# A change to a kernel

A Trainium2 kernel in Tile. Each change is traced through the code before it is run; then its result is given, and at the end why.

## The inputs

From the reference program:

~~~python
kernel_name = 'mk_gnn_resnorm_d2_gnn_r32_e9f945'
~~~

The reference program's inputs, by name, type and shape:

~~~text
x: float32 [3125, 128]
src: int32 [100000]
dst: int32 [100000]
edge_attr_16: float32 [100000, 16]
edge_weight: float32 [100000]
node_vec1: float32 [3125, 1]
L0_gnn_w_enc: float32 [128, 128]
L0_gnn_b_enc: float32 [128]
L0_gnn_g_enc: float32 [128]
L0_gnn_be_enc: float32 [128]
L0_gnn_w_time: float32 [32, 1]
L0_gnn_b_time: float32 [32]
L0_gnn_g_time: float32 [32]
L0_gnn_be_time: float32 [32]
L0_gnn_wm: float32 [2, 160, 320]
L0_gnn_bm: float32 [2, 160]
L0_gnn_gm: float32 [2, 160]
L0_gnn_bem: float32 [2, 160]
L0_gnn_wu: float32 [2, 160, 320]
L0_gnn_bu: float32 [2, 160]
L0_gnn_gu: float32 [2, 160]
L0_gnn_beu: float32 [2, 160]
L0_gnn_wg: float32 [2, 1, 160]
L0_gnn_bg: float32 [2, 1]
L0_gnn_w_out: float32 [128, 160]
L0_gnn_b_out: float32 [128]
L1_gnn_Wl: float32 [3, 128, 128]
L1_gnn_bl: float32 [3, 128]
L1_gnn_Wr: float32 [3, 128, 128]
L1_gnn_br: float32 [3, 128]
L1_gnn_We: float32 [3, 16, 128]
L1_gnn_att_w: float32 [3, 4, 32]
L1_gnn_bias: float32 [3, 128]
L1_gnn_gamma: float32 [3, 128]
L1_gnn_beta: float32 [3, 128]
L1_gnn_Wf: float32 [128, 128]
L1_gnn_bf: float32 [128]
~~~

## The kernel

This version passes the check below. Parts that the changes do not touch are left out, as marked.

~~~python
from contextlib import ExitStack, contextmanager
import numpy as np
import concourse.bass as bass
import concourse.tile as tile
from concourse import mybir
from concourse._compat import with_exitstack
F32 = mybir.dt.float32
BF = mybir.dt.bfloat16
I32 = mybir.dt.int32
AF = mybir.ActivationFunctionType
OP = mybir.AluOpType
AX = mybir.AxisListType
ET = mybir.EngineType
ds = bass.ds
N = 3125
K = 25
KD = K + 1
P = 125
ND = KD * P
E = 100000
EP = E + 128
J = 806
JM = 798
G = 6
NG, NGM = (J + G - 1) // G, JM // G
NHG, NHM = (J + 2) // 3, JM // 3
NB = 7
H = 128
D = 160
TD = 32
NH = 4
CH = 32
W1 = H + NH
SB = 3 * D
CG = 3
T = CG * G
AH0, AH1 = 8, 4
NEG = -1.0e30
PAD = 200.0
def chunk_times(chunks):
    end = 6 * (chunks[-1][1] + 1)
    b, at, pace = [], {}, {}
# ... lines 43 to 49 stand in the diff
            if g - 1 in at:
# ... lines 51 to 57 stand in the diff
TAIL = [(NGM, NG - 1)]
TAKES = [(1, 3, 9, 11), (1, 3, 9, 11, 17, 19), (1,)]
BANKS = (2, 2, 1)
def spaced(wanted, row, gap):
    starts = []
    for w in wanted:
        s = max(w, starts[-1] + gap if starts else 0)
        while any(sum(s + h - o in TAKES[row] for o in starts) >= BANKS[row] for h in TAKES[row]):
            s += 1
        starts.append(s)
    return starts
def points(summed, row):
    wanted, n = [], 0
    for d in range(K):
        tiles = min(JM, JM * ((d + 1) / K) ** 0.5 + 3)
        while summed(n) < tiles:
            n += 1
        wanted.append(n)
        if d in (10, 18):
            wanted.append(n + 4)
    starts = spaced(wanted, row, 1 if row == 2 else 5)
    return [(s, summed(s)) for s in starts]
ADDS = sorted(chunk_times(CHUNKS)[3].values())
POINTS = [points(lambda n: min(JM, 3 * (n - 3)), r) for r in range(2)]
POINTS.append(points(lambda n: sum(t < 6 * n for t in ADDS), 2))
def point_bounds():
    a = np.full((128, 3), -1.0, np.float32)
    for r, pts in enumerate(POINTS):
        assert len(pts) <= 128
        a[128 - len(pts):, r] = [j for _, j in pts]
    return a
V0 = [("b_enc", 128), ("g_enc", 128), ("be_enc", 128),
      ("w_time", 32), ("b_time", 32), ("g_time", 32), ("be_time", 32)]
for _l in range(2):
    V0 += [(f"{n}{_l}", D) for n in ("gm", "bem", "gu", "beu")]
NVB = sum(n for _, n in V0)
for _l in range(2):
    V0 += [(f"{n}{_l}", D) for n in ("bm", "bu")]
V0 += [("bg", 2), ("b_out", 128)]
V1 = []
for _i in range(3):
    V1 += [(f"{n}{_i}", 128) for n in ("bl", "br", "att")]
V1 += [("bf", 128)]
def offsets(v):
    o, d = 0, {}
    for n, s in v:
        d[n] = (o, s)
        o += s
    return d, o
O0, NV0 = offsets(V0)
O1, NV1 = offsets(V1)
def rows_bcast(ap, parts, offset, n):
    return bass.AP(tensor=ap.tensor, offset=ap.offset + offset, ap=[[0, parts], [1, n]])
@with_exitstack
def gnn_kernel(ctx: ExitStack, tc: tile.TileContext, x, src, dst, wgt, attr, nodev, bounds,
               vec0, vec1, cols1, w_enc, wm, wu, wg, w_out, wlr, we, wf, out):
    nc = tc.nc
    V, S, PE, PO = nc.vector, nc.scalar, nc.tensor, nc.gpsimd
    cp = ctx.enter_context(tc.tile_pool(name="consts", bufs=1))
    ctx.enter_context(tc.manual_schedule())
    cur = {}
    class Scratch:
        def tile(self, *a, **k):
            return cur["pool"].tile(*a, **k)
    @contextmanager
    def scratch(name):
        with tc.tile_pool(name=name, bufs=2, reuse_waits="tile") as p:
            old, cur["pool"] = cur.get("pool"), p
            yield p
            cur["pool"] = old
    sw = Scratch()
    def psum(name):
        return tc.tile_pool(name=name, bufs=1, space=bass.MemoryType.PSUM)
    def C(name, shape, dt=F32, pool=None):
        return (pool or cp).tile(shape, dt, name=name)
    def Dr(name, shape, dt=F32):
        return tc.dram_tile(shape, dt, name=name)
    tabA = [Dr(f"tabA{i}", [ND, D]) for i in range(2)]
    tabL = [Dr(f"tabL{i}", [ND, W1]) for i in range(3)]
    attr_slot = Dr("attr_slot", [NB * 128, 2048])
    at_d = Dr("at_d", [NG, 96, G * 128], BF)
    relrow = Dr("relrow", [NB * 128, 128], BF)
# ... lines 140 to 205 left out
    wl = [C(f"wl{i}", [128, 2, W1]) for i in range(3)]
    we6 = [C(f"we6_{i}", [96, W1], BF) for i in range(3)]
    blr = [C(f"blr{i}", [128, 2, W1]) for i in range(3)]
# ... lines 209 to 219 left out
    idf = C("idf", [128, 128])
    V.tensor_scalar(idf, io, pc, None, op0=OP.is_equal)
    idb = C("idb", [128, 128], BF)
    V.tensor_copy(idb, idf)
    ones = C("ones", [128, 128])
    V.memset(ones, 1.0)
    onesb = C("onesb", [128, 1], BF)
# ... lines 227 to 230 left out
    ac1 = acc.rearrange("p k f -> p (k f)")[:, :KD * W1].rearrange("p (k f) -> p k f", f=W1)
    b3 = C("b3", [P, KD * SB], BF)
    b31v = b3.rearrange("p (k s) -> p k s", s=SB)[:, :, :3 * W1].rearrange("p k (q f) -> p k q f", q=3)
# ... lines 234 to 237 left out
    b30 = [b3, uo[:P].bitcast(BF)]
# ... lines 239 to 253 left out
    def ks(g):
        return list(range(3 * g, min(K, 3 * g + 3)))
# ... lines 256 to 260 left out
    def kreg(engine, j):
        j4 = j & ~3
        if regs.get(engine, (None, None))[0] != j4:
            b, c = divmod(j4, 128)
            regs[engine] = (j4, load_regs(engine, kt[b:b + 1, c:c + min(4, J - j4)], K - 1))
# ... lines 266 to 305 left out
    junk = C("junk", [P, 800], BF, pool=pw)
# ... lines 307 to 348 left out
    def branches(*pair):
# ... lines 350 to 352 left out
        def yes():
            with g as br:
                box.append(br)
# ... lines 356 to 361 left out
    def pre_tiles():
# ... lines 363 to 366 left out
        V.tensor_scalar(dg, idf[:K, :K], nlc, None, op0=OP.mult)
# ... lines 368 to 402 left out
        PE.transpose(pp[0:NB, 64:192], kso[:, 0], idf)
# ... lines 404 to 420 left out
    def pre_points():
# ... lines 422 to 425 left out
        PE.transpose(pp[0:3, 64:192], cnt, idf)
# ... lines 427 to 435 left out
    def pre_block(b):
# ... lines 437 to 443 left out
        relb = pw.tile([128, 128], BF, name="relb", bufs=2)
# ... lines 445 to 447 left out
        PE.transpose(pp[:, 192:320], slf, idf)
# ... lines 449 to 456 left out
        PE.transpose(pp[:, 320:448], sl_w[:, b], idf)
        S.activation(wT[:, b * 128:(b + 1) * 128], pp[:, 320:448], AF.Copy)
# ... lines 459 to 485 left out
    with psum("pe0") as ps:
        d = {}
        def e0(g):
            p = d["p", g] = ps.tile([128, 512], F32, name="tp", bufs=3)
            for i, k in enumerate(ks(g)):
                PE.transpose(p[:, i * P:(i + 1) * P], xs[:, k], idf[:P, :P])
        def e1(g):
            w = len(ks(g)) * P
            t = d["x", g] = sw.tile([128, 3 * P], F32, name="xT")
            S.activation(t[:, :w], d.pop(("p", g))[:, :w], AF.Copy)
        def e2(g):
            p = d["p", g] = ps.tile([128, 512], F32, name="ez", bufs=2)
# ... lines 498 to 523 left out
        def e7(g):
            kk = ks(g)
            p1 = ps.tile([128, 512], F32, name="tp", bufs=3)
            p2 = ps.tile([128, 512], F32, name="tp", bufs=3)
            for i, k in enumerate(kk):
                PE.transpose(p1[:, i * P:(i + 1) * P], ha[:, k, :H], idf[:P, :P])
            for i, k in enumerate(kk):
                PE.transpose(p2[:TD, i * P:(i + 1) * P], ha[:, k, H:], idf[:P, :P])
            d["h", g] = p1, p2
        def e8(g):
            a, b = 3 * P * g, min(N, 3 * P * (g + 1))
            p1, p2 = d.pop(("h", g))
            S.activation(oT[:, a:b], p1[:, :b - a], AF.Copy)
            S.activation(hT2[:TD, a:b], p2[:TD, :b - a], AF.Copy)
# ... lines 538 to 544 left out
        def e9(g):
            d["t", g] = table(g, 0, D, ps.tile([128, 512], F32, name="tb", bufs=2))
        def e10(g):
# ... lines 548 to 550 left out
            S.activation(a[:, :m], d.pop(("t", g))[:P, :m * D].rearrange("p (m f) -> p m f", f=D), AF.Copy)
            nc.sync.dma_start(tabA[0].rearrange("(k p) f -> p k f", p=P)[:, kk[0]:kk[0] + m], a[:, :m])
        def t0(g):
            p = table(g, D, D + 1, ps.tile([128, 512], F32, name="tp", bufs=3))
            d["t", g] = p[:P, :len(ks(g)) * (D + 1)].rearrange("p (m f) -> p m f", f=D + 1)
        def t1(g):
# ... lines 557 to 559 left out
            S.activation(b30v[0][:, kk[0]:kk[0] + m, 0], p[:, :, :D], AF.Copy)
            S.activation(gate[:, 0, kk[0]:kk[0] + m].unsqueeze(2), p[:, :, D:], AF.Copy)
# ... lines 562 to 566 left out
        def t3(g):
            kk = ks(g)
            m = len(kk)
            S.activation(b30v[0][:, kk[0]:kk[0] + m, 1], d["f", g][:, :m], AF.Copy)
# ... lines 571 to 593 left out
        pipe(NG3, [t0, t1, t2, t3, t4], {1: pre_points})
# ... lines 595 to 612 left out
    def tiles(g):
        return range(g * G, min(J, (g + 1) * G))
    def thirds(n):
        return range(3 * n, min(J, 3 * n + 3))
    def weights1(i):
# ... lines 618 to 626 left out
        wes = sw.tile([16, 1, W1], F32, name="wes", bufs=1)
        nc.sync.dma_start(wes[:, 0, :H], we[i])
        ext(wes, 16, 1)
        w3 = sw.tile([16, 3, W1], BF, name="w3", bufs=1)
        r = sw.tile([16, W1], F32, name="w3r", bufs=1)
# ... lines 632 to 664 left out
    def split_hops(key, d, full, view):
        def a(p, q):
            S.activation(at(view[:, :, 0], q(ET.Activation)), full(p), AF.Copy)
# ... lines 668 to 670 left out
        def c(p, q):
            S.activation(at(view[:, :, 1], q(ET.Activation)), d["r", p], AF.Copy)
# ... lines 673 to 676 left out
    def update_hops(l, ps):
# ... lines 678 to 680 left out
        def bank():
            return ps.tile([128, 512], F32, name="ms", bufs=2)
        def h0(p, q):
# ... lines 684 to 694 left out
            S.activation(hm[:, :D], at(hs, q(ET.Activation)), AF.Copy)
# ... lines 696 to 699 left out
        def h1(p, q):
            t = d["t", p] = bank()
            hm = d["h", p]
            PE.transpose(t[:, :P], hm[:, :H], idf[:P, :P])
            PE.transpose(t[:, P:2 * P], hm[:, D + TD:], idf[:P, :P])
            PE.transpose(t[:2 * TD, 2 * P:3 * P], hm[:, H:D + TD], idf[:P, :P])
        def h2(p, q):
# ... lines 707 to 709 left out
            S.activation(t1.rearrange("f s p -> f (s p)"), t[:, :2 * P], AF.Copy)
            S.activation(t2[:2 * TD], t[:2 * TD, 2 * P:3 * P], AF.Copy)
# ... lines 712 to 718 left out
        def h4(p, q):
# ... lines 720 to 724 left out
            S.activation(z, t[:P, :D], AF.Copy)
# ... lines 726 to 740 left out
        def h10(p, q):
            t = d["t", p] = bank()
            h = d["hn", p]
            PE.transpose(t[:, 0:P], h[:, :H], idf[:P, :P])
            PE.transpose(t[:TD, P:2 * P], h[:, H:], idf[:P, :P])
        def h11(p, q):
# ... lines 747 to 749 left out
            S.activation(t1, t[:, 0:P], AF.Copy)
            S.activation(t2[:TD], t[:TD, P:2 * P], AF.Copy)
            d["t", p] = t1, t2
            hn = d.pop(("hn", p))
            if l == 0:
                S.activation(at(hb, q(ET.Activation)), hn, AF.Copy)
        hops = [h0, h1, h2, h3, h4, h6, h7, h8, h9, h10, h11]
        if l == 0:
# ... lines 758 to 762 left out
            sa, sb_, sc, se = split_hops("0", d, lambda p: d["f", p], b30v[1])
            def h13(p, q):
                t = d.pop(("t", p))
                a = sw.tile([P, D], F32, name="pa")
                S.activation(a, t[:P, :D], AF.Copy)
                nc.sync.dma_start(rows_of(tabA[1], q(ET.SP)), a)
                f = d["f", p] = sw.tile([P, D], F32, name="pf", bufs=2)
                S.activation(f, t[:P, D:2 * D], AF.Copy)
                S.activation(at(gate[:, 1].unsqueeze(2), q(ET.Activation)), t[:P, 2 * D:2 * D + 1], AF.Copy)
            return hops + [h12, h13, sa, sb_, sc, se]
# ... lines 773 to 779 left out
        def g2(p, q):
# ... lines 781 to 785 left out
            S.activation(o, t[:P, :H], AF.Copy)
# ... lines 787 to 800 left out
        def g7(p, q):
            t = d["t", p] = bank()
            PE.transpose(t[:, :P], d["o", p], idf[:P, :P])
        def g8(p, q):
            o = d.pop(("o", p))
            t1 = sw.tile([128, P], F32, name="pt")
            S.activation(t1, d["t", p][:, :P], AF.Copy)
            S.activation(at(ha[:, :, :H], q(ET.Activation)), o, AF.Copy)
            d["t", p] = t1
        def g9(p, q):
            t1 = d.pop(("t", p))
            t = d["t", p] = bank()
            PE.matmul(t[:P, :2 * W1], t1, wl[0].rearrange("p s f -> p (s f)"), start=True, stop=True)
        def g10(p, q):
            f = d["f", p] = sw.tile([P, 2, W1], F32, name="pf1", bufs=3)
            V.tensor_tensor(f, d.pop(("t", p))[:P, :2 * W1].rearrange("p (s f) -> p s f", s=2), blr[0][:P], op=OP.add)
# ... lines 817 to 826 left out
    def edge_pass0(l):
# ... lines 828 to 831 left out
        ps = es.enter_context(psum(f"pe0{l}"))
        gt, rb, oh, zb, sb, sbb, sp, scp, st, hk = {}, {}, {}, {}, {}, {}, {}, {}, {}, {}
        hops = update_hops(l, ps)
# ... lines 835 to 840 left out
        def rows(g):
            n = len(tiles(g))
            rb[g] = sw.tile([128, G, 128], BF, name="rb", bufs=3)
            nc.sync.dma_start(rb[g][:, :n], bass.AP(tensor=relrow.tensor, offset=relrow.offset + g * G * 128,
                                                    ap=[[0, 128], [128, n], [1, 128]]))
        def onehot(g):
            n = len(tiles(g))
            o = sw.tile([128, G, 128], BF, name="oh", bufs=2)
            V.tensor_scalar(o[:, :n], rb.pop(g)[:, :n], pc, None, op0=OP.is_equal)
            oh[2 * g], oh[2 * g + 1] = o[:, 0:3], o[:, 3:6]
        def zmm(n):
            z = zb[n] = ps.tile([128, 3, D], F32, name="z", bufs=3)
            for i, j in enumerate(thirds(n)):
# ... lines 854 to 856 left out
                PE.matmul(z[:, i], idf, gt[n][:, i, :], start=False, stop=True)
        def strans(m, n, a, c):
            s = sp[n] = ps.tile([128, 6, 128], BF, name="sp", bufs=1)
            if m is not None:
                for i, j in enumerate(thirds(m)):
                    PE.transpose(s[:, i, :], oh[m][:, i, :], idb)
            if a is not None:
                for i in range(3 * c, min(3 * c + 3, len(tiles(a)))):
                    PE.transpose(s[:96, 3 + i - 3 * c], hk["x", a][:, i].rearrange("p a b -> p (a b)"), idb)
# ... lines 866 to 872 left out
        def scopy(n):
            m = len(thirds(n))
            sb[n] = sw.tile([128, 3, P], F32, name="S", bufs=3)
            p = sp[n]
            for i, j in enumerate(thirds(n)):
                S.activation(sb[n][:, i, :], p[:, i, :P], AF.Copy, scale=wT[:, j:j + 1])
            if l == 0:
                sbb[n] = sw.tile([128, 3, P], BF, name="Sb", bufs=3)
                S.activation(sbb[n][:, :m], p[:, :m, :P], AF.Copy)
# ... lines 882 to 891 left out
        def scatter(n):
            scp[n] = ps.tile([P, 3, D + 2], F32, name="sc", bufs=2)
            for i, j in enumerate(thirds(n)):
                o = scp[n][:, i]
                PE.matmul(o[:, :D + 1], sb[n][:, i, :], vr[n % 3][:, i, :], start=True, stop=True)
# ... lines 897 to 902 left out
        def at0(g):
            n = len(tiles(g))
            t = sw.tile([128, G, 16], F32, name="ati", bufs=3)
            nc.sync.dma_start(t[:, :n], attr_slot.rearrange("j (e f) -> e j f", f=16)[:, g * G:g * G + n])
            hk["t", g] = t
        def at_hi(g):
            n = len(tiles(g))
            t = hk["t", g]
            hk["x", g] = x6 = sw.tile([128, G, 6, 16], BF, name="x6", bufs=4)
            S.activation(x6[:, :n, 0:3, :], t[:, :n].unsqueeze(2).to_broadcast([128, n, 3, 16]), AF.Copy)
        def at_r(g):
            n = len(tiles(g))
            hk["r", g] = r = sw.tile([128, G, 16], F32, name="atr", bufs=3)
            V.tensor_tensor(r[:, :n], hk.pop(("t", g))[:, :n], hk["x", g][:, :n, 0, :], op=OP.subtract)
        def at_mid(g):
            n = len(tiles(g))
            S.activation(hk["x", g][:, :n, 3:5, :],
                         hk["r", g][:, :n].unsqueeze(2).to_broadcast([128, n, 2, 16]), AF.Copy)
# ... lines 921 to 924 left out
        def at_out(n, g, c):
# ... lines 926 to 928 left out
            o = sw.tile([96, 3, 128], BF, name="ato")
            S.activation(o[:, :m], sp[n][:96, 3:3 + m], AF.Copy)
# ... lines 931 to 935 left out
        if l == 0:
# ... lines 937 to 954 left out
            for u in range(2 * NB):
                extra.setdefault(NHM - AH + u // 2, []).append(lambda u=u: pre_attr(u))
# ... lines 957 to 967 left out
        def steps(lo, hi, main):
# ... lines 969 to 974 left out
            for n in range(lo, hi + (max(3, 2 * (NG + 4) - hi) if main and l else 3)):
# ... lines 976 to 1004 left out
                if has(n) or a is not None:
                    strans(n if has(n) else None, n, a, c)
# ... lines 1007 to 1010 left out
                sp.pop(n, None)
                for f in extra.get(n, []) if main else []:
# ... lines 1013 to 1020 left out
        regs.clear()
# ... lines 1022 to 1030 left out
    negs = C("negs", [1, 2 * NH * (T + 1)], pool=l1)
    V.memset(negs, NEG)
    vr1 = [C(f"vs{q}", [128, G, W1], pool=l1) for q in range(3)]
    def edge_pass1(li):
        AH = AH1
        with scratch(f"ew1{li}"), psum(f"pe1{li}") as ps:
            gt, rb, oh, eat, zb, sb, sp, scp, rl = {}, {}, {}, {}, {}, {}, {}, {}, {}
            AL, DM, ch = {}, {}, {}
            def gather(g):
                gt[g] = sw.tile([128, G, W1], F32, name="gt1", bufs=AH + 8)
# ... lines 1041 to 1043 left out
            def rows(g):
                n = len(tiles(g))
                rb[g] = sw.tile([128, G, 128], BF, name="rb1", bufs=AH)
                nc.sync.dma_start(rb[g][:, :n], bass.AP(tensor=relrow.tensor, offset=relrow.offset + g * G * 128,
                                                        ap=[[0, 128], [128, n], [1, 128]]))
                eat[g] = sw.tile([96, G * 128], BF, name="at1", bufs=AH + 1)
                nc.sync.dma_start(eat[g][:, :n * 128], at_d[g, :, :n * 128])
            def onehot(g):
                n = len(tiles(g))
                oh[g] = sw.tile([128, G, 128], BF, name="oh1", bufs=9)
                V.tensor_scalar(oh[g][:, :n], rb.pop(g)[:, :n], pc, None, op0=OP.is_equal)
            def zmm(g, i):
                if i == 0:
                    zb[g] = []
                if i % 3 == 0:
                    zb[g].append(ps.tile([128, 3, W1], F32, name="z", bufs=3))
                z = zb[g][-1][:, i % 3, :]
                k = kreg(ET.PE, g * G + i)
                for q in range(3):
                    PE.matmul(z, oh[g][:P, i, :], b3[:, ds(k * SB + q * W1, W1)], start=(q == 0), stop=False)
                PE.matmul(z, eat[g][:, i * 128:(i + 1) * 128], we6[li], start=False, stop=False)
                PE.matmul(z, idf, gt[g][:, i, :], start=False, stop=True)
            def score(g, b):
                c, s = part[g]
                n = len(tiles(g))
                if b == 0:
                    if s == 0:
                        AL[c] = sw.tile([128, NH * T], F32, name="AL", bufs=3)
                    rl[g] = sw.tile([128, G, H], F32, name="rl")
# ... lines 1073 to 1078 left out
                a = heads(AL[c], c)[:, :, s * G + 3 * b:s * G + 3 * b + m]
                S.activation(a, zz[:, :m, H:].rearrange("p t h -> p h t"), AF.Copy)
            def score_sum(g):
# ... lines 1082 to 1084 left out
                q = sw.tile([128, NH, G], F32, name="rs")
                V.tensor_reduce(q[:, :, :n].rearrange("p h t -> p t h"),
                                r[:, :n].rearrange("p t (h c) -> p t h c", c=CH), axis=AX.X, op=OP.add)
                a = heads(AL[c], c)[:, :, s * G:s * G + n]
                V.tensor_tensor(a, a, q[:, :, :n], op=OP.add)
                zb.pop(g)
            def nt(c):
                g0, g1 = span[c]
                return min(J, (g1 + 1) * G) - g0 * G
            def heads(a, c):
                return a[:, :NH * nt(c)].rearrange("p (h t) -> p h t", h=NH)
            def c_load(c):
                t = nt(c)
                j0 = span[c][0] * G
                pn = sw.tile([128, 4, 128], F32, name="pn", bufs=3)
                for hd in range(NH):
# ... lines 1101 to 1104 left out
            def c_cut(c):
                t = nt(c)
                cr = ch[c]["cr"]
                pr = ch[c]["pr"] = sw.tile([1, 2, NH * (T + 1)], F32, name="pr", bufs=3)
                S.activation(pr.rearrange("p q t -> p (q t)"), negs, AF.Copy)
                S.activation(cut(pr, 0, t)[:, :, :t], cr[:, 3, :t].unsqueeze(1).to_broadcast([1, NH, t]), AF.Copy)
                S.activation(cut(pr, 1, t)[:, :, 1:], cr[:, 2, :t].unsqueeze(1).to_broadcast([1, NH, t]), AF.Copy)
            def cut(a, q, t):
                return a[:, q, :NH * (t + 1)].rearrange("p (h t) -> p h t", h=NH)
            def c0(c):
                R = NH * nt(c)
                d = ch[c]
                if c == len(CHUNKS) - 1:
                    d["mp"] = ps.tile([128, 512], F32, name="z", bufs=3)
                else:
                    d["mp"] = ps.tile([128, 512], F32, name="mc", bufs=1)
                PE.transpose(d["mp"][:R, 0:128], AL[c][:, :R], idf)
            def c1_(c):
                R = NH * nt(c)
# ... lines 1124 to 1128 left out
            def c2(c):
                R = NH * nt(c)
                d = ch[c]
                for q, col in ((0, 0), (1, 127)):
                    PE.matmul(d["mp"][0:1, 128 + 128 * q:128 + 128 * q + R], d["L"][:R, 0, col:col + 1],
                              idf[:R, :R], start=True, stop=True)
            def c3(c):
                t = nt(c)
                R = NH * t
                d = ch[c]
                d["rw"] = rw = sw.tile([1, 2, NH * (T + 1)], F32, name="rw")
                d["sc"] = sw.tile([1, 2, NH * (T + 1)], F32, name="sc_")
                S.activation(cut(rw, 0, t)[:, :, t:], negs[:, :NH].unsqueeze(2), AF.Copy)
                S.activation(cut(rw, 0, t)[:, :, :t], d["mp"][0:1, 128:128 + R].rearrange("p (h t) -> p h t", h=NH),
                             AF.Copy)
                S.activation(cut(rw, 1, t)[:, :, 1:], d["mp"][0:1, 256:256 + R].rearrange("p (h t) -> p h t", h=NH),
                             AF.Copy)
                S.activation(cut(rw, 1, t)[:, :, 0:1],
                             negs[:, :NH].unsqueeze(2) if c == 0 else ch["carry"], AF.Copy)
            def c3s(c):
                t = nt(c)
                d = ch[c]
                cr, pr, rw, sc_ = d["cr"], d["pr"], d["rw"], d["sc"]
                cc = d["cc"] = sw.tile([1, 2, NH * T], F32, name="cc")
                W = NH * (t + 1)
                V.tensor_tensor_scan(sc_[:, 0, :W][:, ::-1], pr[:, 0, :W][:, ::-1], rw[:, 0, :W][:, ::-1], NEG,
                                     OP.add, OP.max)
                V.tensor_tensor_scan(sc_[:, 1, :W], pr[:, 1, :W], rw[:, 1, :W], NEG, OP.add, OP.max)
                V.tensor_tensor(heads(cc[:, 0], c), cut(sc_, 0, t)[:, :, 1:],
                                cr[:, 1, 1:t + 1].unsqueeze(1).to_broadcast([1, NH, t]), op=OP.add)
                V.tensor_tensor(heads(cc[:, 1], c), cut(sc_, 1, t)[:, :, :t],
                                cr[:, 1, :t].unsqueeze(1).to_broadcast([1, NH, t]), op=OP.add)
                ch["carry"] = cut(sc_, 1, t)[:, :, t:]
            def c4(c):
                R = NH * nt(c)
                d = ch[c]
                for q in range(2):
                    PE.matmul(d["mp"][:R, 384 + q:385 + q], d["cc"][:, q, :R], ones[0:1, 0:1], start=True, stop=True)
            def c5(c):
                R = NH * nt(c)
                d = ch[c]
                cs = sw.tile([128, 2], F32, name="ccs")
                S.activation(cs[:R], d["mp"][:R, 384:386], AF.Copy)
                L = d["L"]
                V.scalar_tensor_tensor(L[:R, 1], d["pn"][:R, 2], cs[:R, 1:2], L[:R, 0], op0=OP.add, op1=OP.max)
                V.scalar_tensor_tensor(L[:R, 0], d["pn"][:R, 3], cs[:R, 0:1], L[:R, 1], op0=OP.add, op1=OP.max)
            def c6(c):
                R = NH * nt(c)
                d = ch[c]
                PE.transpose(d["mp"][:, 0:R], d["L"][:R, 0], idf[:R, :R])
            def c7(c):
                t = nt(c)
                d = ch[c]
                DM[c] = sw.tile([128, NH * T], F32, name="DM", bufs=3)
                m = heads(d["mp"], c)
                V.tensor_tensor(heads(DM[c], c), heads(AL.pop(c), c), m, op=OP.subtract)
                f = d["f"] = sw.tile([1, NH], F32, name="ff1", bufs=4)
                V.tensor_tensor(f.unsqueeze(2), cut(d["rw"], 1, t)[:, :, 0:1], m[0:1, :, 0:1], op=OP.subtract)
                V.tensor_scalar(f, f, 0.0, None, op0=OP.min)
                S.activation(f, f, AF.Exp)
                V.tensor_scalar(f, f, -1.0, d["cr"][:, 0, 0:1], op0=OP.add, op1=OP.mult)
            def c9(c):
                g0 = span[c][0]
                PE.matmul(sct(g0)[:, 3 * W1:3 * W1 + NH], sb[g0][0:1, 0, :], ch[c]["f"], start=True, stop=True)
            def c10(c):
                g0 = span[c][0]
                ch.pop(c)
                k = kreg(ET.DVE, g0 * G)
                f = scp[g0][0][:, 3 * W1:3 * W1 + NH]
                a = ac1[:, ds(k, 1), :H].rearrange("p k (h c) -> p (k h) c", c=CH)
                V.scalar_tensor_tensor(a, f.unsqueeze(2).to_broadcast([P, NH, CH]), 1.0, a, op0=OP.add, op1=OP.mult)
                a = ac1[:, ds(k, 1), H:]
                V.scalar_tensor_tensor(a, f.unsqueeze(1), 1.0, a, op0=OP.add, op1=OP.mult)
            def prob(g):
                c, s = part[g]
                n = len(tiles(g))
                v = vr1[g % 3]
                S.activation(v[:, :n, H:].rearrange("p t h -> p h t"), heads(DM[c], c)[:, :, s * G:s * G + n], AF.Exp)
            def weigh(g):
                n = len(tiles(g))
                v = vr1[g % 3]
                (PO if g >= NGM - 6 and g % 2 else V).tensor_tensor(
# ... lines 1211 to 1226 stand in the diff
                if i == 3 or (i == 0 and g not in scp):
                    sct(g)
                PE.matmul(scp[g][-1][:, i % 3 * W1:(i % 3 + 1) * W1], sb[g][:, i, :], vr1[g % 3][:, i, :],
                          start=True, stop=True)
# ... lines 1231 to 1237 stand in the diff
                ac = at(ac1, k)
                V.tensor_scalar(rd, ac[:, H:], 1e-16, None, op0=OP.add)
                V.reciprocal(rd, rd)
                o_[p] = sw.tile([P, NH, CH], F32, name="o1")
# ... lines 1242 to 1251 stand in the diff
                k = q(ET.DVE)
                V.bn_stats(at(bst, k), at(oT.rearrange("f (k p) -> f k p", p=P), k))
            hops = [p0, p1, p2, p3]
            pts = Points(2, hops, [s for s, _ in POINTS[2]], tile_of(2))
            part = {g: (c, g - g0) for c, (g0, g1) in enumerate(CHUNKS + TAIL) for g in range(g0, g1 + 1)}
            span = CHUNKS + TAIL
            def stream(chunks, main):
                ev = []
                def emit(t, order, f, *a):
                    ev.append((t, order, len(ev), f, a))
                lo, hi = chunks[0][0], chunks[-1][1] + 1
                b, weights, scat, adds = chunk_times(chunks)
                for q, cg in enumerate(chunks):
                    c = span.index(cg)
                    emit(6 * cg[0], 1, c_load, c)
                    emit(b[q][0] - 6, 1, c_cut, c)
                    for f, t in zip((c0, c1_, c2, c3, c3s, c4, c5, c6, c7), b[q]):
                        emit(t, 2, f, c)
                    emit(scat[cg[0], 0], 2, c9, c)
                    emit(adds[cg[0], 0], 2, c10, c)
                for g in range(lo, hi):
                    if g >= lo + AH:
                        emit(6 * (g - AH), 0, gather, g)
                        emit(6 * (g - AH), 0, rows, g)
# ... lines 1276 to 1290 stand in the diff
                        emit(6 * s, 0.5, pts.step, s)
                for g in range(lo, min(lo + AH, hi)):
                    gather(g)
                    rows(g)
                onehot(lo)
                for _, _, _, f, a in sorted(ev, key=lambda e: e[:3]):
                    f(*a)
                return last + 1
            pts.rest(stream(CHUNKS, True))
            left = nc.values_load(lt_i[2:3, 0:1], min_val=0, max_val=1)
            with tc.If(left == 1):
                stream(TAIL, False)
                every = Points(2, hops, [2 * k for k in range(K)], lambda engine, p: p)
                every.rest(0)
            regs.clear()
    def node_update1(i):
        with scratch(f"nw1{i}"), psum(f"pn1{i}") as ps:
            if i < 2:
                PO.memset(acc, 0.0)
            mu = sw.tile([128, 6], F32, name="mu")
            V.bn_aggr(mu[:, 0:2], bst[:, :K])
            S.activation(mu[:, 2:3], mu[:, 1:2], AF.Sqrt, bias=eps)
            V.reciprocal(mu[:, 2:3], mu[:, 2:3])
            V.tensor_tensor(mu[:, 3:4], mu[:, 2:3], c1[:, 3 * i + 1:3 * i + 2], op=OP.mult)
            V.tensor_scalar(mu[:, 4:5], mu[:, 0:1], mu[:, 3:4], -1.0, op0=OP.mult, op1=OP.mult)
            V.tensor_tensor(mu[:, 5:6], mu[:, 4:5], c1[:, 3 * i + 2:3 * i + 3], op=OP.add)
            d = {}
            def cols(g):
                return oT[:, 3 * P * g:min(N, 3 * P * (g + 1))]
            def n0(g):
                S.activation(cols(g), cols(g), AF.Identity, scale=mu[:, 3:4], bias=mu[:, 5:6])
            def n1(g):
                V.scalar_tensor_tensor(cols(g), cols(g), 0.02, cols(g), op0=OP.mult, op1=OP.max)
            if i < 2:
                def mm(g, s):
                    p = ps.tile([128, 3, W1], F32, name="tb", bufs=4)
                    for q, k in enumerate(ks(g)):
                        PE.matmul(p[:P, q], oT[:, k * P:(k + 1) * P], wl[i + 1][:, s], start=True, stop=True)
                    d["p", g] = p
                def add(g, s, name):
                    m = len(ks(g))
                    f = d["f", g] = sw.tile([P, 3, W1], F32, name=name, bufs=5)
                    V.tensor_tensor(f[:, :m], d.pop(("p", g))[:P, :m],
                                    blr[i + 1][:P, s].unsqueeze(1).to_broadcast([P, m, W1]), op=OP.add)
                def n2(g):
                    mm(g, 0)
                def n3(g):
                    kk = ks(g)
                    add(g, 0, "fl")
                    (nc.sync if g % 2 else nc.scalar).dma_start(
                        tabL[i + 1].rearrange("(k p) f -> p k f", p=P)[:, kk[0]:kk[0] + len(kk)],
                        d.pop(("f", g))[:, :len(kk)])
                def t0(g):
                    mm(g, 1)
                def t1(g):
                    add(g, 1, "fr")
                def t2(g):
                    kk = ks(g)
                    S.activation(b31v[:, kk[0]:kk[0] + len(kk), 0], d["f", g][:, :len(kk)], AF.Copy)
                def t3(g):
                    kk = ks(g)
                    f = d["f", g][:, :len(kk)]
                    V.tensor_tensor(f, f, b31v[:, kk[0]:kk[0] + len(kk), 0], op=OP.subtract)
                def t4(g):
                    kk = ks(g)
                    S.activation(b31v[:, kk[0]:kk[0] + len(kk), 1], d["f", g][:, :len(kk)], AF.Copy)
                def t5(g):
                    kk = ks(g)
                    m = len(kk)
                    V.tensor_tensor(b31v[:, kk[0]:kk[0] + m, 2], d.pop(("f", g))[:, :m],
                                    b31v[:, kk[0]:kk[0] + m, 1], op=OP.subtract)
                pipe(NG3, [n0, n1, n2, n3])
                pipe(NG3, [t0, t1, t2, t3, t4, t5])
                return
            def f2(g):
                p = d["p", g] = ps.tile([128, 512], F32, name="tb", bufs=3)
                for q, k in enumerate(ks(g)):
                    PE.matmul(p[:P, q * H:(q + 1) * H], oT[:, k * P:(k + 1) * P], wfs, start=True, stop=True)
            def f3(g):
                kk = ks(g)
# ... lines 1371 to 1396 left out
def sort_edges(tc, dst, src, wgt, attr, s_dst, s_src, s_wgt, s_attr, s_cnt, io, pc, ones, p):
    nc = tc.nc
    V, S, PE, PO = nc.vector, nc.scalar, nc.tensor, nc.gpsimd
    with tc.tile_pool(name="sort", bufs=1) as sp:
        z = sp.tile([P, 26], I32, name="sz")
        V.memset(z, 0)
        nc.sync.dma_start(s_cnt.rearrange("(p c) -> p c", p=P), z)
        low = sp.tile([P, P], F32, name="slow")
        V.tensor_scalar(low, io[:P, :P], pc[:P], None, op0=OP.is_lt)
        up = sp.tile([P, P], F32, name="sup")
        V.tensor_scalar(up, io[:P, :P], pc[:P], None, op0=OP.is_gt)
        dumpi = sp.tile([P, 1], F32, name="sdump")
        V.tensor_scalar(dumpi, pc[:P], float(N), None, op0=OP.add)
        pad = sp.tile([128, 16], I32, name="spad")
        V.memset(pad, 0)
        padf = sp.tile([128, 16], F32, name="spadf")
# ... lines 1413 to 1417 left out
        def sweep(place):
            with tc.For_i(0, E, P) as e0:
                q = "b" if place else "a"
                di = sp.tile([P, 1], I32, name="sdi" + q)
                nc.sync.dma_start(di, dst[ds(e0, P)].unsqueeze(1))
                dr = sp.tile([P, P], I32, name="sdr" + q)
                a = dst[ds(e0, P)]
                nc.sync.dma_start(dr, a.unsqueeze(0).to_broadcast([P, P]))
                df = sp.tile([P, 1], F32, name="sdf" + q)
                V.tensor_copy(df, di)
                eq = sp.tile([P, P], F32, name="seq" + q)
                rk = sp.tile([P, 6], F32, name="srk" + q)
                V.tensor_scalar(eq, dr, df, 0.0, op0=OP.is_equal, op1=OP.add, accum_out=rk[:, 0:1])
                V.scalar_tensor_tensor(eq, eq, 1.0, low, op0=OP.mult, op1=OP.mult, accum_out=rk[:, 1:2])
                ci = sp.tile([P, 1], I32, name="sci" + q)
# ... lines 1433 to 1435 left out
                new = sp.tile([P, 1], I32, name="snew" + q)
# ... lines 1437 to 1439 left out
                to = sp.tile([P, 1], I32, name="sto" + q)
# ... lines 1441 to 1443 left out
                if place:
                    pos = sp.tile([P, 1], I32, name="spos")
                    V.tensor_tensor(pos, rk[:, 2:3], rk[:, 1:2], op=OP.add)
                    si = sp.tile([P, 1], I32, name="ssi")
                    nc.sync.dma_start(si, src[ds(e0, P)].unsqueeze(1))
                    wi = sp.tile([P, 1], F32, name="swi")
                    nc.sync.dma_start(wi, wgt[ds(e0, P)].unsqueeze(1))
                    ai = sp.tile([P, 16], F32, name="sai")
# ... lines 1452 to 1456 left out
        ci = sp.tile([P, K], I32, name="scnt")
        nc.sync.dma_start(ci, s_cnt[0:N].rearrange("(p c) -> p c", p=P))
        cf = sp.tile([P, K + 1], F32, name="scf")
        V.memset(cf[:, 0:1], 0.0)
        V.tensor_copy(cf[:, 1:], ci)
        cs = sp.tile([P, K + 1], F32, name="scs")
        V.tensor_tensor_scan(cs, ones[:P, :K + 1], cf, 0.0, OP.mult, OP.add)
        PE.matmul(p, up, cs[:, K:K + 1], start=True, stop=True)
        pb = sp.tile([P, 1], F32, name="spb")
        V.tensor_copy(pb, p)
        co = sp.tile([P, K], I32, name="sco")
# ... lines 1468 to 1470 left out
def layout(i):
# ... lines 1472 to 1476 left out
    for n, s in V0:
        if n in ("bg", "b_out", "w_time") or "_" in n:
            vec0.append(g(n).reshape(-1))
        else:
            vec0.append(g(n[:-1])[int(n[-1])].reshape(-1))
# ... lines 1482 to 1504 left out
~~~

## The check

Each version is built for the chip and then run in the instruction-level simulator with its race detector on. The run must end, and the outputs must be finite and agree with the reference within bounds. A version can fail by a data race, a semaphore race, a deadlock, NaN or inf, wrong values, a read of memory that it has not written, or a refusal by the build. The simulator fills memory that was never written with NaN and refuses most reads of bytes that still belong to an earlier tile. Tile gives a tile its slot at its first write; tiles of one tag take their slots in the order in which the code first writes them, while other ready work may be reordered; a deadlock over slots is found when the kernel is built.

## Change 1, to the kernel above

~~~diff
--- before.py
+++ after.py
@@ -43,7 +43,7 @@
     for g0, g1 in chunks:
         late = g1 >= chunks[-1][1] - 4
         steps = (0, 1, 2, 3, 3, 5, 6, 7, 8) if late else (0, 1, 4, 5, 6, 9, 10, 13, 14)
-        t0 = max(6 * (g1 + 1) + 3, b[-1][-1] + 1 if b and g1 < chunks[-1][1] else 0)
+        t0 = max(6 * (g1 + 1) + 4, b[-1][-1] + 1 if b and g1 < chunks[-1][1] else 0)
         b.append([t0 + t for t in steps])
         for g in range(g0, g1 + 1):
             at[g] = b[-1][-1] + 1
@@ -51,7 +51,7 @@
                 at[g] = max(at[g], at[g - 1] + (3 if pace[g - 1] == 3 else 6 if at[g - 1] + 6 < end else 7))
             pace[g] = 6 if at[g] < end else 3
     scat = {(g, i): at[g] + 6 + i * pace[g] / 6 for g in at for i in range(6)}
-    add = {(g, i): scat[g, i] + pace[g] / 2 for g, i in scat}
+    add = {(g, i): scat[g, i] + pace[g] * 2 / 3 for g, i in scat}
     assert list(add.values()) == sorted(add.values())
     return b, at, scat, add
 CHUNKS = [(g, g + CG - 1) for g in range(0, NGM - 4, CG)] + [(NGM - 4, NGM - 3), (NGM - 2,) * 2, (NGM - 1,) * 2]
@@ -1211,16 +1211,25 @@
                     v[:, :n, :H].rearrange("p t (h c) -> p t h c", c=CH),
                     gt.pop(g)[:, :n, :H].rearrange("p t (h c) -> p t h c", c=CH),
                     v[:, :n, H:].unsqueeze(3).to_broadcast([128, n, NH, CH]), op=OP.mult)
-            def strans(g):
+            def strans(g, turns):
                 n = len(tiles(g))
-                sp = ps.tile([128, G, 128], BF, name="sp", bufs=1)
+                sp = spare()
                 o = oh.pop(g)
                 for i in range(n):
-                    PE.transpose(sp[:, i, :], o[:, i, :], idb)
+                    PE.transpose(sp[0][:, i, :], o[:, i, :], idb)
+                for p in list(wait_) if turns else ():
+                    turn(p, sp)
+                    wait_.remove(p)
                 sb[g] = sw.tile([128, G, P], F32, name="S1", bufs=3)
-                S.activation(sb[g][:, :n], sp[:, :n, :P], AF.Copy)
+                S.activation(sb[g][:, :n], sp[0][:, :n, :P], AF.Copy)
+            def spare():
+                t = ps.tile([128, 512], F32, name="sp", bufs=1)
+                return t[:, :384].bitcast(BF).rearrange("p (g e) -> p g e", g=G), t[:, 384:384 + P]
+            def turn(p, sp):
+                PE.transpose(sp[1], o_[p].rearrange("p h c -> p (h c)"), idf[:P, :P])
+                o_[p] = sp[1]
             def sct(g):
-                t = ps.tile([P, 3 * W1 + NH], F32, name="sc", bufs=2)
+                t = ps.tile([P, 3 * W1 + NH], F32, name="sc", bufs=3)
                 scp.setdefault(g, []).append(t)
                 return t
             def scatter(g, i):
@@ -1231,7 +1240,7 @@
             def add(g, i):
                 a = ac1[:, ds(kreg(ET.DVE, g * G + i), 1), :]
                 V.tensor_tensor(a, scp[g][i // 3][:, i % 3 * W1:(i % 3 + 1) * W1].unsqueeze(1), a, op=OP.add)
-            o_ = {}
+            o_, wait_ = {}, []
             def p0(p, q):
                 k = q(ET.DVE)
                 rd = sw.tile([P, NH], F32, name="rd")
@@ -1242,10 +1251,11 @@
                 V.tensor_tensor(o_[p], ac[:, :H].rearrange("p (h c) -> p h c", c=CH),
                                 rd.unsqueeze(2).to_broadcast([P, NH, CH]), op=OP.mult)
             def p1(p, q):
-                t = ps.tile([128, P], F32, name="ms", bufs=1)
-                PE.transpose(t, o_[p].rearrange("p h c -> p (h c)"), idf[:P, :P])
-                o_[p] = t
+                wait_.append(p)
             def p2(p, q):
+                if p in wait_:
+                    wait_.remove(p)
+                    turn(p, spare())
                 S.activation(at(oT.rearrange("f (k p) -> f k p", p=P), q(ET.Activation)), o_.pop(p), AF.Identity,
                              bias=c1[:, 3 * li:3 * li + 1])
             def p3(p, q):
@@ -1276,15 +1286,15 @@
                     if g > lo:
                         emit(6 * (g - 1), 0, onehot, g)
                     emit(weights[g], 5, prob, g)
-                    emit(weights[g], 5, strans, g)
+                    emit(weights[g], 5, strans, g, weights.get(g + 1, 6 * J) >= 6 * (weights[g] // 6 + 1))
                     emit(weights[g] + 3, 7, weigh, g)
                     for i in range(len(tiles(g))):
                         emit(6 * g + i, 3, zmm, g, i)
                         emit(scat[g, i], 4, scatter, g, i)
                         emit(adds[g, i], 8, add, g, i)
-                    emit(6 * g + 3, 9, score, g, 0)
-                    emit(6 * g + 6, 6, score, g, 1)
-                    emit(6 * g + 6, 6, score_sum, g)
+                    emit(6 * g + 4, 6, score, g, 0)
+                    emit(6 * g + 7, 6, score, g, 1)
+                    emit(6 * g + 7, 6, score_sum, g)
                 last = int(max(adds.values())) // 6 + 1
                 if main:
                     for s in range(last + 1):
~~~

### Trace

1. The hunks, in order.
- `t0`: the chain c0..c7 starts at `6*(g1+1)+4`, one tick later.
- `add`: emitted `pace*2/3` after its scatter (4 or 2 ticks, before 3 or 1.5); moves `ADDS` and `POINTS[2]`.
- `strans`/`spare`/`turn`: tag "sp" becomes `[128,512]` F32, with a BF view of columns 0..383 and an F32 view of 384..508; the point transposes now write the second view.
- `sct`: tag "sc" goes from 2 slots to 3.
- `wait_`: a new Python list.
- `p1`, `p2`: tag "ms" leaves this pool; `p2` calls `turn` itself if `p` still waits.
- The `turns` argument; `score` at 6g+4 and 6g+7, `score_sum` at 6g+7; touches tag "z".

2. PSUM banks in `pe1{li}`. Before: z 3, mc 1, sp 1, sc 2, ms 1 = 8. After: z 3, mc 1, sp 1, sc 3 = 8. "sp" is 512×4 = 2048 B, one bank. "sc" is (396+4)×4 = 1600 B. The Trainium skill, "PSUM — Partial Sum Buffer", gives 8 banks of 2 KiB per partition. The total fits exactly.

3. Operands of the new views. 384 F32 columns are 768 BF, split as 6×128; slice i starts at byte 256·i, even length, unit step. `sp[1]` covers bytes 1536..2035, shape [128,125], and receives the transpose of an F32 [125,128] tile. The same PSUM page says a 2-byte transpose clears the bank's bits and overwrites, and clearing leaves data alone. `turn` follows the six BF transposes on TensorE and nothing in this bank accumulates. Both readers are ScalarE, and each reads only bytes its tile received: `sp[0][:, :n, :P]` and `sp[1]`. Accesses by TensorE and ScalarE to one tile are ordered by Tile.

4. The timeline. NG = 135, NGM = 133, `end` = 798. `range(0,129,3)` gives chunks (0,2)..(126,128), then (129,130), (131,131), (132,132); late means g1 ≥ 128.
- Chunk (0,2): t0 = 22, last step 36; at[0..2] = 37, 43, 49.
- Middle chunk (3c..3c+2): at = 18c+37, +43, +49, so at[g] = 6g+37 up to g = 125 (787).
- (126,128): t0 = 778, ends 786; at[126] = 793 (787+6 < 798); at[127] = 800 (799 is not below 798, so +7), pace 3; at[128] = 803.
- (129,130): t0 = 790, ends 798; at = 806, 809. (131): t0 = 799, ends 807; at = 812. (132): t0 = 802, ends 810; at = 815.
The assert on `add`: last add of 126 is 793+6+5+4 = 808, first of 127 is 800+6+2 = 808, and later ones step by 0.5. The list is sorted.

5. Can a "sp" tile be allocated while the previous one still has an unissued reader on a blocking path? "sp" has one slot. After `turn`, that tile's last reader is the activation in `p2`. Point steps are emitted at 6s, order 0.5. The class `Points` is left out; hops are taken one per step, with starts at least one step apart from `spaced(..., 1)`.
- Middle: `p1(p)` at 6s, `strans` at 6s+1 with next weight 6s+7 ≥ 6s+6, so `turns` is true. `p2(p)` at 6s+6 reads before the next `strans` at 6s+7.
- Window 792..797: `strans(126)` at 793, next 800, turns true.
- Window 798..803: 800 has next 803 < 804, false; 803 has next 806, true. Likewise 806 false, 809 true, 812 false, 815 true (default 4836).
Only the last `strans` before a step turns, so the `p2` read always precedes the next `strans` in issue order.

6. Can two points overwrite `sp[1]`? If `p1(p+1)` is issued before `p2(p)` in a step, `wait_` still holds only p+1, since p was removed at its turn. From tick 816 and in `rest`, no `strans` runs: `p2(p)` finds p waiting, calls `spare()`, `turn`, and reads at once. The next `spare()` waits on that read, already issued on ScalarE. The step at 816 may read the tile of 815; any `spare()` comes at 822 or later. One point per tile in every case.

7. Tag "o1" has the pool's 2 slots. `p0(p)` writes at step s; the turn falls between steps s+1 and s+2, before `p0(p+2)` at step s+2 or later. In the `p2` fallback the turn is at step s+2 itself. If `p0(p+2)` is issued first there, its multiply on VectorE waits for `turn(p)` on TensorE, which needs `o_[p]` (written earlier) and the "sp" slot, freed by `p2(p-1)` a step earlier. That activation does not depend on `p0(p+2)`. No cycle forms.

8. Tag "sc", 3 slots. With a = at[g], pace 6: tile A is first written at a+6 (`c9` order 2 or scatter 0), B at a+9; adds on A run a+10..a+12, on B a+13..a+15. A′ at a+12 takes the third slot. B′ at a+15 takes A's slot, freed at a+12. A″ at a+18 takes B's. At the change of pace: A127 at 806 reuses B125 (freed 802); B127 at 807.5 reuses A126 (805); A128 at 809 reuses B126 (808); B128 at 810.5 reuses A127 (809). Each release precedes its reuse. `c10` at `adds[g0,0]`, order 2, stays ahead of `add` order 8.

9. Tag "z", 3 slots. Group g writes A at 6g and B at 6g+3. A is read by `score(g,0)` at 6g+4, B by `score(g,1)` at 6g+7. B(g+1) at 6g+9 reuses A(g); A(g+2) at 6g+12 reuses B(g). At 6g+6 the live tiles are A(g), freed, B(g) and A(g+1). The last chunk's `mp` takes a "z" slot at 802, after `score(132,1)` at 799. Lines 1073–1078 and 1082–1084 are left out; the printed `score_sum` reads `r` and `AL`. `c0` at 6·g1+10 follows `score_sum(g1)` at 6·g1+7.

10. Lifetimes stretched or moved by one tick.
- "oh1", 9 slots: `onehot(g+9)` at 6g+48 follows `strans(g)` at 6g+37. At the end, `onehot(132)` at 786 reuses oh[123], read at 775.
- "gt1", 12 slots: `gather(g+12)` at 6g+48 follows `weigh(g)` at 6g+40.
- "mc", 1 slot: `c7` at 18c+36 precedes the next `c0` at 18c+40.
- "S1" and `vr1[g%3]`: group g+3 writes at a+18 (a+9 at pace 3) and the last scatter of g is at a+11 (a+8.5). For g = 126: 804 against 806.

11. Points against adds. `summed(n)` counts `ADDS` below 6n, and `ADDS` comes from the same `chunk_times(CHUNKS)`; `point_bounds` stores those counts. Step s is emitted at 6s, after every add with t < 6s on VectorE. The last add is 815+6+2.5+2 = 825.5, `last` = 138, and n = 138 reaches 798 tiles. There are 27 points, under 128.

12. The tail stream. End = 810, t0 = 814, at = 823 and 826, pace 3; group 134 has 2 tiles. `pts.rest` has drained `wait_` through `p2`, so these `strans` turn nothing. `every` starts points two steps apart, each through the `spare()` fallback inside the `If`.

13. Weighing. Banks sum to 8, slot reuse follows release in every tag counted, and each new read has a writer in its own tile. The riskiest new access is `p2`'s read of `sp[1]` in the single "sp" slot, where an early `strans` would give a deadlock; the argument `weights.get(g + 1, 6 * J) >= 6 * (weights[g] // 6 + 1)` closes it, and `if p in wait_` covers steps without a `strans`. The residual risks are a slot deadlock through the unprinted `Points` order and a refusal over the mixed-dtype bank. The version is expected to pass.

Verdict before the run: it passes the check (chance of passing: 82 in 100).

### Result

The version passed the check.

## Why change 1 passed

A near version deadlocked:

~~~text
DeadlockException: Deadlock detected!
Tile sp_65256 (needed by I-65257, InstMatmult from kernel.py::1219) is waiting for a slot of tag 'sp' (without tag= or offset=, a tile's tag is its name) of pool 'pe10' (bufs=1); all of that tag's slots are held by sp_65219.
If the tiles on a line above must be live at the same time, raise bufs= for their tag or give some of them another tag.
  line 1511, in kernel: with tile.TileContext(nc) as tc:
~~~

From that version to this one:

~~~diff
--- before.py
+++ after.py
@@ -1212,5 +1212,5 @@
                     gt.pop(g)[:, :n, :H].rearrange("p t (h c) -> p t h c", c=CH),
                     v[:, :n, H:].unsqueeze(3).to_broadcast([128, n, NH, CH]), op=OP.mult)
-            def strans(g):
+            def strans(g, turns):
                 n = len(tiles(g))
                 sp = spare()
@@ -1218,7 +1218,7 @@
                 for i in range(n):
                     PE.transpose(sp[0][:, i, :], o[:, i, :], idb)
-                for p in wait_:
+                for p in list(wait_) if turns else ():
                     turn(p, sp)
-                wait_.clear()
+                    wait_.remove(p)
                 sb[g] = sw.tile([128, G, P], F32, name="S1", bufs=3)
                 S.activation(sb[g][:, :n], sp[0][:, :n, :P], AF.Copy)
@@ -1287,5 +1287,5 @@
                         emit(6 * (g - 1), 0, onehot, g)
                     emit(weights[g], 5, prob, g)
-                    emit(weights[g], 5, strans, g)
+                    emit(weights[g], 5, strans, g, weights.get(g + 1, 6 * J) >= 6 * (weights[g] // 6 + 1))
                     emit(weights[g] + 3, 7, weigh, g)
                     for i in range(len(tiles(g))):
~~~

Tag "sp" has one slot (`bufs=1`). After `turn`, its tile stays live until the activation in `p2` reads `sp[1]`, and point steps are emitted only at `6 * s`. The deciding rule comes from the code and the message: no `spare()` may be first written between a `turn` and its `p2`.

Up to group 126 the `strans` calls fall one per six-tick window. After that they come two per window: 800 and 803, 806 and 809, 812 and 815. The argument `weights.get(g + 1, 6 * J) >= 6 * (weights[g] // 6 + 1)` is false for 800, 806 and 812, so only the last call before a step turns.

The near version turned in every `strans`. Its message shows sp_65256, needed by I-65257, waiting in 'pe10' for the slot that sp_65219 holds. The message does not name the groups. By `points`, d = 21 wants 751.6 tiles and starts at step 134, so `p1` likely falls at 810. Then `strans` at 812 turns and `strans` at 815 needs the slot. Its ScalarE copy is likely queued ahead of the `p2` read at 816 that frees the slot. That build gave no program. The passing version on a chip: not run.

The trace in hindsight. Step 5 decided it: its windows recount as 800, 806 and 812 not turning and 793, 803, 809 and 815 turning, which is the guard the near version lacked.

Steps 5 to 7 and 12 rested on the left-out `Points` class, taking one hop per step. Step 9 rested on the left-out body of `score`. The pass settles, for the build and the simulator, both doubts of step 13: no slot deadlock through the `Points` order, and no refusal of the bank with BF and F32 views.

To carry over. When a change parks a second result in a one-slot PSUM tag and its reader is issued later, list every allocation of that tag between the write and that read. Include the stretch where the schedule's pace shortens.
